# A change to a kernel

A Trainium2 kernel in raw Bass. Each change is traced through the code before it is run; then its result is given, and at the end why.

## The inputs

From the reference program:

~~~python
kernel_name = 'mk_gnn_ffn_d2_gnn_r16_5e4a3f'
~~~

The reference program's inputs, by name, type and shape:

~~~text
x: float32 [3125, 256]
src: int32 [53125]
dst: int32 [53125]
L0_gnn_Wl0: float32 [256, 512]
L0_gnn_bl0: float32 [512]
L0_gnn_Wr0: float32 [256, 512]
L0_gnn_gamma0: float32 [512]
L0_gnn_beta0: float32 [512]
L0_gnn_Wl1: float32 [512, 512]
L0_gnn_bl1: float32 [512]
L0_gnn_Wr1: float32 [512, 512]
L0_gnn_gamma1: float32 [512]
L0_gnn_beta1: float32 [512]
L0_gnn_Wl2: float32 [512, 256]
L0_gnn_bl2: float32 [256]
L0_gnn_Wr2: float32 [512, 256]
L0_gnn_gamma2: float32 [256]
L0_gnn_beta2: float32 [256]
L0_ffn_W_fx: float32 [256, 512]
L0_ffn_b_fx: float32 [512]
L0_ffn_W_x: float32 [256, 512]
L0_ffn_b_x: float32 [512]
L0_ffn_W_slice: float32 [64, 64]
L0_ffn_b_slice: float32 [64]
L0_ffn_W_q: float32 [64, 64]
L0_ffn_W_k: float32 [64, 64]
L0_ffn_W_v: float32 [64, 64]
L0_ffn_W_out: float32 [512, 256]
L0_ffn_b_out: float32 [256]
L0_ffn_temperature: float32 [1, 8, 1, 1]
L1_gnn_W1: float32 [256, 256]
L1_gnn_b1: float32 [256]
L1_gnn_W2: float32 [256, 256]
L1_gnn_b2: float32 [256]
L1_gnn_a: float32 [1]
L1_ffn_Wr: float32 [256, 8]
L1_ffn_br: float32 [8]
L1_ffn_ln_g: float32 [8, 256]
L1_ffn_ln_b: float32 [8, 256]
L1_ffn_W1: float32 [8, 256, 1024]
L1_ffn_b1: float32 [8, 1024]
L1_ffn_W2: float32 [8, 1024, 256]
L1_ffn_b2: float32 [8, 256]
~~~

## The kernel

This version passes the check below. Parts that the changes do not touch are left out, as marked.

~~~python
import concourse.bass as bass
from concourse import mybir
from contextlib import ExitStack, contextmanager
P = 128
N = 3125
EDGES = 53125
F = 256
HID = 512
T = -(-N // P)
TAIL = N - (T - 1) * P
BT = 5
NB = T // BT
# ... lines 13 to 18 left out
EC = -(-EDGES // P)
GQ = 8
GE = GQ * P
NG = EC // GQ
RW = 512
ER = EC * P // RW
# ... lines 25 to 30 stand in the diff
ZW = 2000
AHEAD = BT + 3
ASIZE = NB * P * AROW
EPS = 1e-5
LN_SCALE = 1024.0
BN_BOUND = 56.0
# ... lines 37 to 55 left out
ALU, ACT, AX = mybir.AluOpType, mybir.ActivationFunctionType, mybir.AxisListType
class Order:
    def __init__(self, eng, sem):
        self.eng, self.sem, self.base, self.n, self.turn, self.per = eng, sem, 0, 0, None, 0
    def mark(self, ins):
        ins.then_inc(self.sem, 1)
        self.n += 1
    def settle(self):
        if self.turn is None:
            self.eng.wait_ge(self.sem, self.base + self.n)
        else:
            self.eng.wait_ge(self.sem, self.turn * self.per + (self.base + self.n))
    @contextmanager
    def loop(self, count, per):
        self.base, self.n = self.base + self.n, 0
# ... lines 71 to 74 left out
        self.base, self.n, self.turn = self.base + count * per, 0, None
    @contextmanager
    def loop_from(self, first, end, per):
        self.base, self.n = self.base + self.n - first * per, 0
# ... lines 79 to 82 left out
        self.base, self.n, self.turn = self.base + end * per, 0, None
def build(nc, x, src, dst, w, out):
    ctx = ExitStack()
    with ctx:
# ... lines 87 to 94 left out
        at_flat = dram("at_counts", (ASIZE + GE * SPREAD, 1), fp16)
        odd_flat = dram("odd_counts", (ASIZE + GE * SPREAD, 1), fp16)
# ... lines 97 to 105 left out
        harena = sb("harena", [P, 12864])
# ... lines 107 to 116 left out
        ident = sb("ident", [P, P])
# ... lines 118 to 143 left out
        ps = ctx.enter_context(nc.psum_tensor("ps", [P, 8, 512], fp32))
# ... lines 145 to 147 left out
        turned = [runs(turned_rows16[:, s * BT * BC:(s + 1) * BT * BC], a=BT) for s in range(TURNS)]
        eint = harena[0:ER, 6432:6432 + 3 * RW].bitcast(i32).rearrange("p (a c) -> p a c", a=3)
        eflt = harena[0:ER, 7968:7968 + 4 * RW].rearrange("p (a c) -> p a c", a=4)
        ekeyT = harena[0:ER, 10016:10016 + RW]
        in_block = harena[0:ER, 11300:11300 + NR]
        row_group_i = harena[0:ER, 11310:11311].bitcast(i32)
# ... lines 154 to 160 stand in the diff
        weight_ps = ps[:, 4:8, :].rearrange("p k c -> p (k c)")[:, 0:2 * GE - P]
        krow = ring[:, 2752:2752 + LOOK * GE].rearrange("p (a c) -> p a c", a=LOOK)
        ejunk = [late[:, q * GE // 2:(q + 1) * GE // 2].bitcast(fp16) for q in range(6)] + [
            ring[:, 6848 + q * GE // 2:6848 + (q + 1) * GE // 2].bitcast(fp16) for q in range(GQ - 6)]
        ecount = ring[:, 7872:7872 + 4 * GQ].rearrange("p (a c) -> p a c", a=4)
        eshift = ring[:, 7904:7904 + 4 * GQ].rearrange("p (a c) -> p a c", a=4)
        eidx = harena[:, 10600:10600 + EC].bitcast(i32)
        evalue = harena[:, 11016:11016 + EC // 2].bitcast(fp16)
        etrash_i = ring[:, 8000:8000 + GQ].bitcast(i32)
        etrash = ring[:, 8008:8008 + GQ]
# ... lines 171 to 271 left out
        consts_ready, filled, edges_in, x_in, zero_ready, zeroed = map(sem, (
            "consts_ready", "filled", "edges_in", "x_in", "zero_ready", "zeroed"))
        fold_in, fold_pe, fold_dve = map(sem, ("fold_in", "fold_pe", "fold_dve"))
        keys_dve, key_stored = map(sem, ("keys_dve", "key_stored"))
        krow_in = [sem(f"krow_in{s}") for s in range(LOOK)]
        compared, idx_ready, even_added, odd_added, tables_summed = map(sem, ("compared", "idx_ready", "even_groups_added", "odd_groups_added", "tables_summed"))
# ... lines 278 to 281 left out
        dve_order, pool_order = sem("dve_order"), sem("pool_order")
# ... lines 283 to 351 left out
        def _(sp):
            sp.wait_ge(filled, 2)
            cut = (ER - 1) * RW
            for a, e in ((0, src), (1, dst)):
                for p0, p1 in ((0, 96), (96, ER - 1)):
                    sp.dma_start(eint[p0:p1, a, :], e[p0 * RW:p1 * RW].rearrange("(p c) -> p c", c=RW)).then_inc(edges_in, 16)
                sp.dma_start(eint[ER - 1:ER, a, 0:EDGES - cut], e[cut:EDGES].rearrange("(p c) -> p c", p=1)).then_inc(edges_in, 16)
            sp.dma_start(wx_in, w["L0_ffn_W_x"].rearrange("(d p) f -> p d f", p=P)).then_inc(fold_in, 16)
            sp.dma_start(wsl, w["L0_ffn_W_slice"]).then_inc(fold_in, 16)
            sp.dma_start(bxT, w["L0_ffn_b_x"].rearrange("(h c) -> c h", c=DH), allow_slow_non_contiguous=True).then_inc(fold_in, 16)
            sp.dma_start(temp_row, w["L0_ffn_temperature"].rearrange("a h b c -> a (h b c)")).then_inc(fold_in, 16)
            sp.dma_start(bsl_row, w["L0_ffn_b_slice"].rearrange("(a g) -> a g", a=1)).then_inc(fold_in, 16)
# ... lines 364 to 370 stand in the diff
            with sp.Fori(0, NG // LOOK - 1) as i:
# ... lines 372 to 378 stand in the diff
                    sp.wait_ge(chunk_used[q], done)
                    sp.dma_start(chunk_flat[q], table[:, bass.ds(b, 1), q * BT * BC:(q + 1) * BT * BC].rearrange("p o e -> p (o e)")).then_inc(chunk_in[q], 16)
            def released(k, b):
                landed = sp.value_load(release[:, k, b:b + 1], min_val=GROUP, max_val=NG * GROUP)
                sp.nop(nofuse=True)
                sp.wait_ge((even_added, odd_added)[k], landed)
                sp.nop(nofuse=True)
# ... lines 386 to 444 left out
            def load_rows(c, s):
                e = bass.ds(sp.value_load(ids[:, bass.ds(c, 1)], min_val=0, max_val=EXPERTS - 1), 1)
# ... lines 447 to 454 left out
            with sp.Fori(1, CHUNKS // 2) as g:
                for s in range(2):
                    sp.wait_ge(e_gelu, g * (2 * EK) + (s * EK - EK + 1))
                    sp.nop(nofuse=True)
                    e = load_rows(g * 2 + s, s)
                    sp.wait_ge(e_y, g * 2 + (s + 1))
                    sp.nop(nofuse=True)
                    load_second(e, s)
            sp.wait_ge(y_used, CHUNKS + 2)
            for b in range(0, NB, 2):
                r = slice(b * BC, min((b + 1) * BC, N))
# ... lines 466 to 468 left out
        def _(pool):
# ... lines 470 to 475 left out
            o.mark(nc.gpsimd.memset(ident[:, :], 0.0))
            o.mark(nc.gpsimd.memset(tri[:, :], 1.0))
            o.mark(nc.gpsimd.memset(rowmask[:, :], 1.0))
            o.mark(nc.gpsimd.memset(eweight, float(GE + 1)))
# ... lines 480 to 483 left out
            o.mark(nc.gpsimd.iota(trash_i.rearrange("p (a b) -> p a b", b=TR // P), pattern=[[0, SC * P // TR], [P, TR // P]], base=T * P + 1, channel_multiplier=1))
            o.mark(nc.gpsimd.iota(etrash_i, pattern=[[P * SPREAD, GQ]], base=ASIZE, channel_multiplier=SPREAD))
            o.settle()
            o.mark(nc.gpsimd.affine_select(out=ident[:, :], in_=ident[:, :], compare_op=ALU.not_equal, fill=1.0, base=0,
                                           pattern=[[-1, P]], channel_multiplier=1))
            o.mark(nc.gpsimd.affine_select(out=tri[:, :], in_=tri[:, :], compare_op=ALU.is_gt, fill=0.0, base=0,
# ... lines 490 to 495 stand in the diff
            o.mark(nc.gpsimd.affine_select(out=eweight, in_=eweight, compare_op=ALU.is_gt, fill=1.0, base=GE - P,
                                           pattern=[[-1, 2 * GE - P]], channel_multiplier=1))
# ... lines 498 to 517 stand in the diff
            pool.wait_ge(ent[0][5], NB * 4 + 1)
            pool.dma_start(wr2, w["L0_gnn_Wr1"].rearrange("(d p) f -> p d f", p=P)).then_inc(wr1_in, 16)
            pool.wait_ge(agg[0][1], NB * 4 + 5)
            pool.dma_start(wl2, w["L0_gnn_Wl1"].rearrange("(d p) f -> p d f", p=P)).then_inc(wl1_in, 16)
            pool.wait_ge(ent[1][5], NB * 8 + 1)
            pool.dma_start(wr3, w["L0_gnn_Wr2"].rearrange("(d p) f -> p d f", p=P)).then_inc(w2_in, 16)
            pool.dma_start(wl3, w["L0_gnn_Wl2"].rearrange("(d p) f -> p d f", p=P)).then_inc(w2_in, 16)
# ... lines 525 to 543 left out
            with pool.Fori(0, NB) as b:
                for i in range(BT):
                    r = bass.ds(b * BT + i, 1)
                    pool.wait_ge(f_rows, b * BT + (i + 1))
                    pool.nop(nofuse=True)
                    nc.gpsimd.tensor_tensor(xrows[:, r, :], xrows[:, r, :], bout.unsqueeze(1), ALU.add).then_inc(f_bias, 1)
                    pool.wait_ge(f_sw, b * BT + (i + 1))
                    pool.wait_ge(f_sum, b * BT + (i + 1))
                    pool.nop(nofuse=True)
# ... lines 553 to 563 left out
            for k in range(2):
                for b in range(NB):
                    tiles, j = slice(b * BT, (b + 1) * BT), slice(k * T + b * BT, k * T + (b + 1) * BT)
                    pool.wait_ge(r_hot, 2 * (k * NB + b + 1))
                    nc.gpsimd.tensor_tensor(hot_column[:, j, 1, :], hot_column[:, j, 1, :], gates[:, k, tiles].unsqueeze(2).to_broadcast([P, BT, SC]),
# ... lines 569 to 588 left out
        def _(act):
            def wait(s, value):
                act.wait_ge(s, value)
                if not isinstance(value, int):
                    act.nop(nofuse=True)
            for l in range(3):
                act.sem_inc(ent[l][1], 1)
                act.sem_inc(ent[l][4], 1)
                act.sem_inc(ent[l][6], 1 if l == 0 else 4)
            act.wait_ge(zero_ready, 1)
            def clear(table, b):
                act.dma_start(table[:, b, :].rearrange("p (k c) -> p k c", c=ZW), zeros16[:, 0:ZW].unsqueeze(1).to_broadcast([P, AROW // ZW, ZW])).then_inc(zeroed, 16)
            for flat in (at_flat, odd_flat):
# ... lines 602 to 607 stand in the diff
            act.dma_start(wr2[:, 0:2, :], w["L0_gnn_Wr0"].rearrange("(d p) f -> p d f", p=P)).then_inc(w0_in, 16)
            act.dma_start(wl2[:, 0:2, :], w["L0_gnn_Wl0"].rearrange("(d p) f -> p d f", p=P)).then_inc(w0_in, 16)
            for b in range(1, NB):
                act.wait_ge(zeroed, 32 * (b + 1))
                clear(at, b)
                clear(odd, b)
# ... lines 614 to 644 left out
            wait(zeroed, 2 * 16 * (NB + 1))
# ... lines 646 to 648 left out
            with act.Fori(0, NB) as b:
                for i in range(BT):
                    wait(rows, b * BT + (i + 1))
                    nc.scalar.activation(hh[:, bass.ds(b * BT + i, 1), :], urow[:, i:i + 1, :], ACT.Copy, scale=LN_SCALE).then_inc(hi, 1)
                wait(tps, b + 2)
                wait(rps, b * 4 + 1)
                nc.scalar.activation(feat[:, 0:2, :], ps[:, 0:4, :].rearrange("p (f k) c -> p f (k c)", f=2)[:, :, 0:BC], ACT.Copy).then_inc(tcopied, 1)
# ... lines 656 to 682 left out
            for l in (1, 2):
# ... lines 684 to 688 left out
                def high_rows(b, tiles):
                    for i in tiles:
                        wait(tps, b * BT + (i + 2))
                        t = bass.ds(b * BT + i, 1)
                        if l == 1:
                            nc.scalar.activation(hh[:, t, :], ps[:, i % 4:i % 4 + 1, :], ACT.Copy, scale=scale_of(1)[:, 0:1]).then_inc(hi, 1)
                        else:
                            nc.scalar.activation(halves(F)[0][:, t, :], ps[:, i % 4:i % 4 + 1, 0:F], ACT.Copy, scale=scale_of(2)[:, 0:1]).then_inc(hi, 1)
# ... lines 697 to 710 left out
                if l == 1:
                    turn_adjacency(0, NB + 3)
                    wait(c_sum, 1)
                    nc.scalar.activation(w3norm, ps[:, 7, SCOL - 1:SCOL], ACT.Sqrt, scale=float(HID)).then_inc(c_norm, 1)
# ... lines 715 to 728 left out
            def transposed_copy(b, i, tps, tcp, bank, columns, base=0):
                wait(tps, b * BT + (base + BT + i + 1))
                nc.scalar.activation(columns, ps[:, bank, 0:F].rearrange("p (f c) -> p f c", f=2), ACT.Copy).then_inc(tcp, 1)
            def f_copy(t, i):
                wait(f_tps, t + 1)
                nc.scalar.activation(feat[:, 0:2, i * P:(i + 1) * P], ps[:, 7, 0:F].rearrange("p (f c) -> p f c", f=2), ACT.Copy).then_inc(f_tcp, 1)
# ... lines 735 to 737 left out
            def f_weights(t, i):
                wait(f_used, t + (BT + 1))
                nc.scalar.activation(tfeat[:, :, bass.ds(t * P, P)], ps[:, 2 + i % 2, :].rearrange("p (k c) -> p k c", k=4), ACT.Copy).then_inc(f_swc, 1)
            three_stages(act.Fori(1, NB), f_copy, f_exps, f_weights)
            wait(c_square, 4)
            nc.scalar.activation(wnorm, wsquare, ACT.Sqrt, scale=float(F)).then_inc(c_norm, 1)
            wait(f_dve, 6)
            nc.scalar.activation(att, att, ACT.Exp, scale=DH ** -0.5).then_inc(f_act, 1)
            def block_sqrt(b):
                wait(ln_var, 6 + b)
                tiles = slice(b * BT, b * BT + BT)
                nc.scalar.activation(ln_s[:, tiles], ln_r[:, tiles], ACT.Sqrt).then_inc(ln_std, 1)
            _, c_tps, c_tcp, c_xps, c_high, _ = conv
            def conv_copy(t, i, k):
                wait(c_tps, t + (k * T + BT + 1))
                nc.scalar.activation(feat[:, 0:2, i * P:(i + 1) * P], turn_out(k, i).rearrange("p (f c) -> p f c", f=2), ACT.Copy).then_inc(c_tcp, 1)
            def conv_high(t, i, k):
                wait(c_xps, t + (k * T + 1))
                nc.scalar.activation(conv_halves[0][0][:, bass.ds(t, 1), 0:F], product_out(k, i).unsqueeze(1), ACT.Copy, scale=scale_of(3 + k)[:, 0:1]).then_inc(c_high, 1)
# ... lines 757 to 762 left out
            def edge_high(c):
                wait(c_ones, 2)
                with act.Fori(0, NB) as b:
                    for i in range(BT):
                        wait(c_deg, b * BT + (c // 2 * T + i + 1))
                        nc.scalar.activation(conv_halves[1][0][:, bass.ds(b * BT + i, 1), 0:F], ps[:, i, 0:F].unsqueeze(1),
                                             ACT.Copy, scale=rdeg[:, i:i + 1]).then_inc(c_hi, 1)
# ... lines 770 to 796 left out
            nc.scalar.activation(evec, ps[:, 6, 0:96], ACT.Copy).then_inc(r_act, 1)
# ... lines 798 to 805 left out
            for b in range(1, NB, 2):
                r = slice(b * BC, min((b + 1) * BC, N))
                act.dma_start(out[r, :], x_sum[r, :]).then_inc(out_stored, 16)
        @block.vector
        def _(dve):
# ... lines 811 to 818 left out
            def step(ins):
                o.mark(ins)
                o.settle()
# ... lines 822 to 824 left out
            o.settle()
            step(V.tensor_scalar(eflt[:, 3, :], eflt[:, 1, :], float(BC), None, ALU.is_ge))
            for k in range(2, NB):
                step(V.scalar_tensor_tensor(out=eflt[:, 3, :], in0=eflt[:, 1, :], scalar=float(k * BC), in1=eflt[:, 3, :], op0=ALU.is_ge, op1=ALU.add))
            o.mark(V.tensor_reduce(row_block, eflt[:, 3, :], AX.X, ALU.max))
            step(V.tensor_scalar(ekeyT, eflt[:, 0, :], float(AROW), None, ALU.mult))
            step(V.scalar_tensor_tensor(out=ekeyT, in0=eflt[:, 2, :], scalar=float(BC - P * AROW), in1=ekeyT, op0=ALU.mult, op1=ALU.add))
            step(V.scalar_tensor_tensor(out=ekeyT, in0=eflt[:, 3, :], scalar=float(P * AROW - BC), in1=ekeyT, op0=ALU.mult, op1=ALU.add))
            V.tensor_tensor(ekeyT, ekeyT, eflt[:, 1, :], ALU.add).then_inc(keys_dve, 1)
# ... lines 834 to 841 stand in the diff
                                   ekey.rearrange("p (g q) -> p g q", q=GQ), ALU.subtract))
            step(V.tensor_copy(weight_ps, eweight))
            def fold_weights():
# ... lines 845 to 856 stand in the diff
                for d in range(2):
                    V.tensor_tensor(wxs[:, d, :].rearrange("p (h g) -> p h g", h=HEADS), ps[:, 1 + d, :].rearrange("p (h g) -> p h g", h=HEADS),
                                    rtemp.unsqueeze(2).to_broadcast([P, HEADS, G]), ALU.mult).then_inc(fold_dve, 1)
                dve.wait_ge(fold_dve, 6)
                o.mark(V.tensor_tensor(slice_bias[:, :].rearrange("p (h g) -> p h g", h=HEADS), bias_raw.rearrange("p (h g) -> p h g", h=HEADS),
                                       rtemp[0:1, :].unsqueeze(2).to_broadcast([1, HEADS, G]), ALU.mult))
            def norm_variance(tiles):
# ... lines 864 to 868 left out
                o.settle()
# ... lines 870 to 873 left out
            def row_stats(t):
                dve.nop(nofuse=True)
                r = bass.ds(t, 1)
                o.mark(V.bn_stats(ln_st[:, r, :].rearrange("p o s -> p (o s)"), xrows[:, r, :].rearrange("p o c -> p (o c)")))
            def layernorm_stats(k):
                o.settle()
                norm_variance(slice(0, T))
# ... lines 881 to 885 left out
            def half_scale(k, cols):
                V.tensor_reduce(scale_of(k)[:, 2:3], amax[:, 0:cols], AX.X, ALU.max).then_inc(sc_col, 1)
                scale_power(k)
                scale_back(k)
            def scale_power(k):
                dve.wait_ge(sc_row, k)
                step(V.tensor_reduce(sc1[:, 0:1], ps[0:1, 7, SCOL:SCOL + P], AX.X, ALU.max))
# ... lines 893 to 899 left out
            def bn_bound(l):
                o.mark(V.scalar_tensor_tensor(out=amax[:, 0:4], in0=vec[l][:, 1, :], scalar=-1.0, in1=vec[l][:, 1, :], op0=ALU.mult, op1=ALU.max))
                o.mark(V.scalar_tensor_tensor(out=amax[:, 4:8], in0=vec[l][:, 2, :], scalar=-1.0, in1=vec[l][:, 2, :], op0=ALU.mult, op1=ALU.max))
                o.settle()
                step(V.scalar_tensor_tensor(out=amax[:, 0:4], in0=amax[:, 0:4], scalar=BN_BOUND, in1=amax[:, 4:8], op0=ALU.mult, op1=ALU.add))
            def block_releases():
                o.mark(V.tensor_copy(row_group, row_group_i))
                o.settle()
                step(V.scalar_tensor_tensor(out=eflt[:, 3, :], in0=eflt[:, 1, :], scalar=float((NB - 1) * BC + HB), in1=eflt[:, 3, :], op0=ALU.is_ge, op1=ALU.add))
                for b in range(NR):
                    o.mark(V.scalar_tensor_tensor(out=ejunk[0][0:ER, 0:RW].rearrange("p (a c) -> p a c", a=RQ), in0=eflt[:, 3, :].rearrange("p (a c) -> p a c", a=RQ),
                                                  scalar=float(b), in1=ones[0:ER, :].unsqueeze(1).to_broadcast([ER, RQ, P]), op0=ALU.is_equal, op1=ALU.mult,
                                                  accum_out=in_block[:, b:b + 1]))
# ... lines 913 to 921 stand in the diff
                step(V.tensor_scalar(odd_groups, groups, 1, None, ALU.arith_shift_right))
                step(V.tensor_tensor(release[:, 0, :], groups, odd_groups, ALU.subtract))
                V.tensor_scalar(release[:, 0:2, :], release[:, 0:2, :], GROUP, None, ALU.mult).then_inc(keys_dve, 1)
                dve.wait_ge(keys_dve, 5)
            def edges_of(i, ahead, groups=range(LOOK)):
                for s in groups:
                    dve.wait_ge(krow_in[s], i * 16 + (16 * ahead + 16))
                    g = i * (LOOK * GQ) + (ahead * LOOK + s) * GQ
                    for q in range(GQ):
                        ins = V.scalar_tensor_tensor(out=ejunk[q], in0=krow[:, s, :], scalar=ekey[:, bass.ds(g + q, 1)], in1=weight_ps[:, GE - P - q * P:2 * GE - P - q * P],
                                                     op0=ALU.is_equal, op1=ALU.mult, accum_out=ecount[:, s, q:q + 1])
                    ins.then_inc(compared, 1)
                    four = bass.ds(g, GQ)
                    dve.wait_ge(compared, i * LOOK + (ahead * LOOK + s + 1))
# ... lines 936 to 946 stand in the diff
                row_stats(t)
            layernorm_stats(1)
            o.settle()
            block_releases()
            rows, hi, lo, tps, tcopied, rps, rdone = ent[0]
            hh, hl = halves(F)
            with o.loop_from(1, NB + 1, 2 * LOOK) as i:
# ... lines 954 to 958 left out
                edges_of(i, 1)
# ... lines 960 to 964 left out
            with o.loop_from(NB + 2, NG // LOOK, 2 * LOOK) as i:
                edges_of(i, 0)
            for l in range(3):
# ... lines 968 to 973 left out
                def column_aggregate(fo):
                    o.settle()
# ... lines 976 to 984 left out
                def aggregated(b, width, between=nothing_between):
                    if l == 0:
# ... lines 987 to 989 left out
                        dve.nop(nofuse=True)
                        own = deginv[:, b * BC:min((b + 1) * BC, N)]
                        if b == NB - 1:
                            o.mark(V.memset(deginv[:, N:], 0.0))
                            o.settle()
# ... lines 995 to 1034 left out
                def aggregated_half(h):
# ... lines 1036 to 1040 left out
                    if h == 1:
                        o.mark(V.memset(deginv[:, N:], 0.0))
                        o.settle()
# ... lines 1044 to 1083 left out
                elif l == 1:
# ... lines 1085 to 1087 left out
                    V.scalar_tensor_tensor(out=feat[:, :, :].rearrange("p a b -> p (a b)")[:, 0:1024], in0=wr[:, 1024:2048], scalar=1.0, in1=wr[:, 1024:2048],
                                           op0=ALU.mult, op1=ALU.mult, accum_out=w3square).then_inc(c_square, 1)
# ... lines 1090 to 1161 left out
            def f_shift(t, i):
# ... lines 1163 to 1166 left out
                V.tensor_tensor(logit[:, s, :].rearrange(H8, h=HEADS), logit[:, s, :].rearrange(H8, h=HEADS),
                                hmax[:, s, :].unsqueeze(2).to_broadcast([P, HEADS, G]), ALU.subtract).then_inc(f_sub, 1)
# ... lines 1169 to 1197 left out
            for k, part in enumerate((qT, kT, vS)):
                V.tensor_copy(part, ps[0:DH, 1 + k, :]).then_inc(f_dve, 1)
            dve.wait_ge(c_sum, 2)
            V.tensor_reduce(wsquare, ps[:, 4, :].rearrange("p (k c) -> p k c", k=2), AX.X, ALU.max).then_inc(c_square, 1)
# ... lines 1202 to 1205 left out
            V.tensor_tensor(a4, lg4, hmax[0:DH, 0, :].unsqueeze(2).to_broadcast([DH, HEADS, G]), ALU.subtract).then_inc(f_dve, 1)
# ... lines 1207 to 1209 left out
            V.tensor_tensor(a4, a4, hrec[0:DH, 0, :].unsqueeze(2).to_broadcast([DH, HEADS, G]), ALU.mult).then_inc(f_dve, 1)
# ... lines 1211 to 1326 left out
            def take_logits(t0, n):
                here = lgt[:, bass.ds(t0, BT), :]
                dve.wait_ge(r_lg, n)
                dve.nop(nofuse=True)
                V.tensor_copy(here, ps[:, 7, 0:BT * EXPERTS].rearrange("p (t e) -> p t e", t=BT)).then_inc(r_lgc, 1)
            def router_picks(t0, n):
                blk = bass.ds(t0, BT)
                here = lgt[:, blk, :]
# ... lines 1335 to 1368 left out
            for e in range(EXPERTS):
                o.mark(V.memset(rank[:, e:e + 1], float(EXPERTS - e)))
            o.mark(V.memset(unit_seg, 1.0))
            o.settle()
            o.mark(V.memset(unit_seg[:, 0:1], 0.0))
            o.mark(V.memset(unit_seg[:, EXPERTS:EXPERTS + 1], 0.0))
            o.settle()
# ... lines 1376 to 1413 left out
            o.mark(V.tensor_scalar(pair_limit, pair_end, float(CAP), None, ALU.mult))
            o.mark(V.tensor_scalar(spill, unit_end[:, 2 * EXPERTS - 1:2 * EXPERTS], float(P), None, ALU.mult))
            o.settle()
            o.mark(V.tensor_scalar(pair_base, pair_start, float(CAP), None, ALU.mult))
            o.mark(V.tensor_scalar(spilled, pair_limit, float(PAIRED), spill, ALU.is_ge, ALU.mult))
            o.mark(V.scalar_tensor_tensor(out=single_shift, in0=single_start, scalar=float(P), in1=pair_limit, op0=ALU.mult, op1=ALU.subtract))
            o.settle()
            o.mark(V.scalar_tensor_tensor(out=single_shift, in0=single_shift, scalar=float(PAIRED), in1=spilled, op0=ALU.add, op1=ALU.subtract))
            step(V.tensor_tensor(plc, plc, pair_base.unsqueeze(2).to_broadcast([P, EXPERTS, T]), ALU.add))
            step(V.tensor_tensor(plc, plc, ps[:, 4, 0:T * EXPERTS].rearrange("p (t e) -> p e t", e=EXPERTS), ALU.add))
            beyond = pri.rearrange("p t e -> p (t e)").rearrange("p (e t) -> p e t", e=EXPERTS)
            o.mark(V.tensor_tensor(beyond, plc, pair_limit.unsqueeze(2).to_broadcast([P, EXPERTS, T]), ALU.is_ge))
            o.mark(V.tensor_scalar(cnt, plc, float(PAIRED), spill, ALU.is_ge, ALU.mult))
            o.settle()
            o.mark(V.tensor_tensor(beyond, beyond, single_shift.unsqueeze(2).to_broadcast([P, EXPERTS, T]), ALU.mult))
# ... lines 1429 to 1431 left out
            o.mark(V.tensor_tensor(passed, chunk_no.unsqueeze(2).to_broadcast([1, CHUNKS, EXPERTS]),
                                   pair_end[0:1, :].unsqueeze(1).to_broadcast([1, CHUNKS, EXPERTS]), ALU.is_ge))
            step(V.tensor_scalar(single_past, single_no, unit_end[0:1, 2 * EXPERTS - 1:2 * EXPERTS], None, ALU.subtract))
            o.mark(V.tensor_tensor(past_single, single_no.unsqueeze(2).to_broadcast(every), single_end[0:1, :].unsqueeze(1).to_broadcast(every), ALU.is_ge))
            o.mark(V.tensor_scalar(single_far, single_past, 0.0, float(CHUNKS), ALU.is_lt, ALU.mult))
            step(V.tensor_scalar(single_half, single_past, 1.0 / CT, float(PAIRS), ALU.mult, ALU.add))
            step(V.tensor_tensor(single_half, single_half, single_far, ALU.add))
            step(V.tensor_tensor(of_single, single_half.unsqueeze(2).to_broadcast(every), pair_end[0:1, :].unsqueeze(1).to_broadcast(every), ALU.is_ge))
            step(V.tensor_tensor(of_single, of_single, past_single, ALU.mult))
            step(V.tensor_reduce(chunk_of, passed, AX.X, ALU.add))
            V.tensor_scalar(ids, chunk_of, float(EXPERTS - 1), None, ALU.min).then_inc(r_dve, 1)
            step(V.tensor_scalar(past, rowmask[:, T - 1:T], -float(SLOTS), float(SLOTS), ALU.mult, ALU.add))
            for k, sel in enumerate((sel1, sel2)):
                step(V.tensor_tensor(pri, sel, plc.rearrange("p e t -> p t e"), ALU.mult))
                step(V.tensor_reduce(slot_at[:, k, :], pri, AX.X, ALU.add))
# ... lines 1447 to 1449 left out
            o.settle()
# ... lines 1451 to 1453 left out
            for k in range(2):
                for b in range(NB):
                    tiles, j = slice(b * BT, (b + 1) * BT), slice(k * T + b * BT, k * T + (b + 1) * BT)
                    o.mark(V.tensor_tensor(hot_column[:, j, 1, :], lane[:, 0:SC].unsqueeze(1).to_broadcast([P, BT, SC]),
                                           slot_column[:, j].unsqueeze(2).to_broadcast([P, BT, SC]), ALU.is_equal))
                    V.tensor_tensor(hot_lane[:, j, :], lane[:, :].unsqueeze(1).to_broadcast([P, BT, P]),
                                    slot_lane[:, j].unsqueeze(2).to_broadcast([P, BT, P]), ALU.is_equal).then_inc(r_hot, 1)
                    o.settle()
                    V.tensor_tensor(hot_column[:, j, 0, :], hot_column[:, j, 1, :], node_no[:, tiles].unsqueeze(2).to_broadcast([P, BT, SC]), ALU.mult).then_inc(r_hot, 1)
# ... lines 1463 to 1466 left out
            step(V.tensor_scalar(slot_pad, slot_node, 0.0, None, ALU.is_equal))
# ... lines 1468 to 1476 left out
            def chunk_out(c, s, unit, k):
# ... lines 1478 to 1480 left out
                V.tensor_tensor(rows, ps[:, 4 + s, 0:k * F].rearrange("p (i c) -> p i c", i=k), b2e[s].unsqueeze(1).to_broadcast([P, k, F]), ALU.add).then_inc(e_b, 1)
                dve.wait_ge(e_b, c + 1)
                V.tensor_tensor(rows, rows, slot_gate[:, bass.ds(unit, k)].unsqueeze(2).to_broadcast([P, k, F]), ALU.mult).then_inc(e_y, 1)
# ... lines 1484 to 1494 left out
        def _(pe):
            M = nc.tensor.matmul
# ... lines 1497 to 1499 left out
                pe.sem_inc(ent[l][5], 1)
            for l in range(3):
                pe.sem_inc(agg[l][1], 1)
            pe.wait_ge(consts_ready, 1)
            pe.wait_ge(keys_dve, 1)
            for q in range(RQ):
# ... lines 1506 to 1513 stand in the diff
                    ins = nc.tensor.transpose(ps[0:DH, n // 4, (n % 4) * P:(n % 4 + 1) * P], wx_in[:, d, h * DH:(h + 1) * DH], ident[:, :])
            ins.then_inc(fold_pe, 1)
            pe.wait_ge(fold_dve, 2)
            M(ps[:, 0, 0:HEADS], ones[0:1, :], rtemp[0:1, :], start=True, stop=True).then_inc(fold_pe, 1)
            for d in range(2):
                for h in range(HEADS):
                    M(ps[:, 1 + d, h * G:(h + 1) * G], wxT[:, h, d * P:(d + 1) * P], wsl, start=True, stop=True)
            for h in range(HEADS):
                ins = M(ps[0:1, 3, h * G:(h + 1) * G], bxT[:, h:h + 1], wsl, start=True, stop=True)
            ins.then_inc(fold_pe, 1)
            def products(b):
                rps, rdone = ent[0][5:7]
                for fo in range(4):
                    k = 2 * (fo % 2)
                    pe.wait_ge(rdone, b * 4 + (fo if fo >= 2 else 1))
                    for h in range(2):
                        for d in range(2):
                            ins = M(ps[:, k + h, 0:HB], wr2[:, d, fo * P:(fo + 1) * P], feat[:, d, h * HB:(h + 1) * HB], start=(d == 0), stop=(d == 1))
                    ins.then_inc(rps, 1)
            def half_products(l, b, h, weights, c=HB):
                nfo = DIMS[l][1]
                rps, rdone = ent[l][5:7]
                for fo in range(nfo):
                    n = h * nfo + fo
                    pe.wait_ge(rdone, b * (2 * nfo) + (n + 1))
                    for d in range(4):
                        ins = M(ps[:, 4 + n % 4, 0:c], weights[:, d, fo * P:(fo + 1) * P], feat[:, d, h * HB:h * HB + c], start=(d == 0), stop=(d == 3))
# ... lines 1541 to 1553 left out
            nc.tensor.transpose(ps[0:NR, 0, 0:ER], in_block, ident[0:ER, 0:ER]).then_inc(fold_pe, 1)
            pe.wait_ge(keys_dve, 4)
            M(ps[0:1, 0, P:P + NR], last_group, ident[0:NR, 0:NR], start=True, stop=True).then_inc(fold_pe, 1)
# ... lines 1557 to 1560 left out
            with pe.Fori(0, NB) as b:
                pe.wait_ge(rows, b * BT + BT)
                pe.wait_ge(ent[0][6], b * 4 + 1)
                for i in range(BT):
                    for f in range(2):
                        c = i * P
                        ins = nc.tensor.transpose(ps[:, 2 * f + c // 512, c % 512:c % 512 + P], urow[:, i, f * P:(f + 1) * P], ident[:, :])
# ... lines 1568 to 1572 left out
            def aggregate(l, b, k, width, last=HB, between=nothing_between):
# ... lines 1574 to 1577 left out
                for q in range(NB):
# ... lines 1579 to 1583 left out
                    for s, f in (sorted(order, key=lambda sf: sf[1]) if q in (0, NB - 1) else order):
                        t = q * BT + s
                        if l == 0 and f == 0:
                            if t == 0:
                                pe.wait_ge(degdone, b + 1)
                            if s == 0:
                                for j in range(BT):
                                    for h, c in ((0, HB), (1, last)):
                                        ins = M(ps[:, 4 + h, 0:c], ones16[:, :], chunk[q][:, j, h * HB:h * HB + c],
# ... lines 1593 to 1597 left out
                        for part in (hh, hl):
                            for h, c in ((0, HB), (1, last)):
                                ins = M(ps[:, 2 * f + h, 0:c], part[:, t, (2 * k + f) * P:(2 * k + f + 1) * P], chunk[q][:, s, h * HB:h * HB + c],
                                        start=(t == 0 and part is hh), stop=(t == T - 1 and part is hl))
# ... lines 1602 to 1605 left out
            def mean_products(l, b, nfi, nfo):
# ... lines 1607 to 1610 left out
                for fo in range(nfo):
                    pe.wait_ge(odone, b * nfo + (fo if fo >= 2 else 1))
                    k = 4 + 2 * (fo % 2)
                    for h in range(2):
                        for d in range(nfi):
                            ins = M(ps[:, k + h, 0:HB], wl2[:, d, fo * P:(fo + 1) * P], feat[:, d, h * HB:(h + 1) * HB],
                                    start=(d == 0), stop=(d == nfi - 1))
                    ins.then_inc(ops, 1)
            def scale_across(k):
                pe.wait_ge(sc_col, k)
                M(ps[0:1, 7, SCOL:SCOL + P], scale_of(k)[:, 2:3], ident[:, :], start=True, stop=True).then_inc(sc_row, 1)
            def scale_spread(k):
                pe.wait_ge(sc_pow, k)
                M(ps[:, 7, SCOL + P:SCOL + P + 1], ones[0:1, :], sc1[:, 2:3], start=True, stop=True).then_inc(sc_all, 1)
# ... lines 1625 to 1635 left out
            def aggregate_half(h):
# ... lines 1637 to 1641 left out
                for q in range(NB):
                    pe.wait_ge(tables_summed, b * NB + h * NB + (q + 1))
                    own = chunk[q][:, :, h * HB:h * HB + c]
                    for j in range(BT):
                        ins = M(ps[:, 4 + h, 0:c], ones16[:, :], own[:, j, :], start=(q + j == 0), stop=(q * BT + j == T - 1))
# ... lines 1647 to 1689 left out
            def next_square(q):
                if q == 1:
                    pe.wait_ge(w2_in, 32)
                    pe.wait_ge(c_square, 1)
                    M(ps[:, 7, SCOL - 1:SCOL], ones[:, :], w3square, start=True, stop=True).then_inc(c_sum, 1)
# ... lines 1695 to 1734 left out
            M(ps[:, 0, :], ones[0:1, :], slice_bias[:, :], start=True, stop=True).then_inc(f_lg, 1)
# ... lines 1736 to 1758 left out
            M(ps[0:DH, 6, :], ones[:, 0:DH], weight_sum, start=True, stop=True).then_inc(f_pe, 1)
# ... lines 1760 to 1895 left out
            nc.tensor.transpose(ps[:, 6, 0:96], evec_in, ident[0:96, 0:96]).then_inc(r_pe, 1)
# ... lines 1897 to 1899 left out
            M(ps[:, 5, 0:T * EXPERTS], ones[:, :], flat, start=True, stop=True).then_inc(r_pe, 1)
# ... lines 1901 to 1963 left out
~~~

## The check

Each version is built for the chip and then run in the instruction-level simulator with its race detector on. The run must end, and the outputs must be finite and agree with the reference within bounds. A version can fail by a data race, a semaphore race, a deadlock, NaN or inf, wrong values, a read of memory that it has not written, or a refusal by the build. The simulator fills memory that was never written with NaN and refuses most reads of bytes that still belong to an earlier tile.

## Change 1, to the kernel above

~~~diff
--- before.py
+++ after.py
@@ -25,6 +25,9 @@
 RQ = RW // P
 LOOK = 4
 FIRST_GROUPS = 8
+EARLY = 2
+PAIR = 2
+PARTS = GQ // PAIR
 GROUP = GQ * 16
 AROW = T * BC
 SPREAD = 64
@@ -154,7 +157,8 @@
         row_group = harena[0:ER, 11311:11312]
         last_group = harena[0:NR, 11312:11313]
         release = harena[0:1, 11320:11320 + 4 * NR].bitcast(i32).rearrange("p (a b) -> p a b", a=4)
-        row_block, first_block = harena[0:ER, 11313:11314], harena[0:1, 11314:11315]
+        row_block, first_block = harena[0:ER, 11313:11314], harena[0:1, 11314:11316]
+        first_rows = harena[0:ER, 0:2 * P].rearrange("p (r c) -> p r c", r=2)
         ekey = ring[:, 0:EC]
         espare = ring[:, EC:2 * EC]
         eweight = ring[:, 832:832 + 2 * GE - P]
@@ -364,7 +368,7 @@
             sp.wait_ge(keys_dve, 1)
             sp.dma_start(key_rows.rearrange("(p c) -> p c", c=RW), ekeyT).then_inc(key_stored, 16)
             sp.wait_ge(key_stored, 16)
-            for s in range(LOOK):
+            for s in range(1, LOOK):
                 sp.dma_start(krow[:, s, :], key_rows[s * GE:(s + 1) * GE].partition_broadcast(P)).then_inc(krow_in[s], 16)
             sp.dma_start(xrows[:, 0:T - 1, :], x[0:(T - 1) * P, :].rearrange("(t p) d -> p t d", p=P)).then_inc(x_in, 16)
             sp.dma_start(xrows[0:TAIL, T - 1, :], x[(T - 1) * P:N, :]).then_inc(x_in, 16)
@@ -372,7 +376,7 @@
                 for s in range(LOOK):
                     sp.wait_ge(compared, LOOK * i + (s + 1))
                     sp.dma_start(krow[:, s, :], key_rows[bass.ds(i * (LOOK * GE) + (s + LOOK) * GE, GE)].partition_broadcast(P)).then_inc(krow_in[s], 16)
-            sp.wait_ge(idx_ready, NG)
+            sp.wait_ge(idx_ready, NG + EARLY * (PARTS - 1))
             sp.wait_ge(keys_dve, 5)
             def load_chunks(table, b, done):
                 for q in range(NB):
@@ -490,6 +494,7 @@
                                            pattern=[[1, P]], channel_multiplier=-1))
             o.mark(nc.gpsimd.affine_select(out=rowmask[:, T - 1:T], in_=rowmask[:, T - 1:T], compare_op=ALU.is_gt, fill=0.0,
                                            base=TAIL, pattern=[[0, 1]], channel_multiplier=-1))
+            o.mark(nc.gpsimd.tensor_copy(first_rows, ident[0:ER, 0:2].unsqueeze(2).to_broadcast([ER, 2, P])))
             o.mark(nc.gpsimd.tensor_copy(lane[:, :], const_i))
             o.mark(nc.gpsimd.tensor_copy(node_no[:, :], node_i))
             o.mark(nc.gpsimd.tensor_copy(trash_row[:, :], trash_i))
@@ -498,20 +503,27 @@
             o.settle()
             nc.gpsimd.tensor_copy(ident16[:, :], ident[:, :]).then_inc(consts_ready, 1)
             def add_group(g, table, added):
-                pool.wait_ge(idx_ready, g + 1)
+                if g >= EARLY:
+                    pool.wait_ge(idx_ready, g + 1 + EARLY * (PARTS - 1))
                 if g >= 2:
                     pool.wait_ge(added, g // 2 * GROUP)
-                for c in range(g * GQ, (g + 1) * GQ):
+                for q in range(GQ):
+                    if g < EARLY and q % PAIR == 0:
+                        pool.wait_ge(idx_ready, g * PARTS + q // PAIR + 1)
+                    c = g * GQ + q
                     nc.gpsimd.indirect_dma_start(
                         out=table, out_offset=bass.IndirectOffsetOnAxis(ap=eidx[:, c:c + 1], axis=0),
                         in_=evalue[:, c:c + 1], in_offset=None, compute_op=ALU.add).then_inc(added, 16)
+            def blocks_cleared(k):
+                cleared = pool.value_load(release[:, 3, k:k + 1], min_val=64, max_val=64 + 32 * (NB - 1))
+                pool.nop(nofuse=True)
+                pool.wait_ge(zeroed, cleared)
+                pool.nop(nofuse=True)
             pool.wait_ge(idx_ready, 1)
-            cleared = pool.value_load(release[:, 3, 0:1], min_val=64, max_val=64 + 32 * (NB - 1))
-            pool.nop(nofuse=True)
-            pool.wait_ge(zeroed, cleared)
-            pool.nop(nofuse=True)
             for g in range(0, NG, 2):
-                if g == FIRST_GROUPS:
+                if g in (0, FIRST_GROUPS):
+                    blocks_cleared(g // FIRST_GROUPS)
+                if g == 2 * FIRST_GROUPS:
                     pool.wait_ge(zeroed, 32 * (NB + 1))
                 add_group(g, at_flat, even_added)
                 add_group(g + 1, odd_flat, odd_added)
@@ -602,6 +614,8 @@
                 act.dma_start(flat[ASIZE:ASIZE + GE * SPREAD, :].rearrange("(p n) a -> p (n a)", p=P), zeros16[:, 0:GE * SPREAD // P]).then_inc(zeroed, 16)
             clear(at, 0)
             clear(odd, 0)
+            act.wait_ge(fold_pe, 2)
+            nc.scalar.activation(krow[:, 0, :], ps[:, 2:4, :].rearrange("p k c -> p (k c)"), ACT.Copy).then_inc(krow_in[0], 16)
             for l in range(3):
                 for k, name in enumerate(("bl", "gamma", "beta")):
                     act.dma_start(vec[l][:, k, 0:DIMS[l][1]], w[f"L0_gnn_{name}{l}"].rearrange("(f p) -> p f", p=P), allow_slow_non_contiguous=True).then_inc(w0_in, 16)
@@ -834,8 +848,10 @@
             dve.wait_ge(consts_ready, 1)
             step(V.tensor_copy(etrash, etrash_i))
             dve.wait_ge(fold_pe, 1)
-            step(V.tensor_reduce(first_block, ps[0:1, 1, 0:2 * FIRST_GROUPS], AX.X, ALU.max))
-            step(V.tensor_scalar(release[:, 3, 0:1], first_block, 32.0, 64.0, ALU.mult, ALU.add))
+            for k in range(2):
+                o.mark(V.tensor_reduce(first_block[:, k:k + 1], ps[0:1, 1, 0:2 * FIRST_GROUPS * (k + 1)], AX.X, ALU.max))
+            o.settle()
+            step(V.tensor_scalar(release[:, 3, 0:2], first_block, 32.0, 64.0, ALU.mult, ALU.add))
             V.tensor_copy(ekey.rearrange("p (r a) -> p a r", a=RQ), ps[:, 0, 0:EC].rearrange("p (a r) -> p a r", a=RQ)).then_inc(keys_dve, 1)
             dve.wait_ge(keys_dve, 2)
             o.mark(V.tensor_tensor(espare.rearrange("p (g q) -> p g q", q=GQ), etrash.unsqueeze(1).to_broadcast([P, NG, GQ]),
@@ -845,12 +861,12 @@
                 dve.wait_ge(fold_in, 16 * 5)
                 step(V.tensor_scalar(temp_row, temp_row, 0.1, 5.0, ALU.max, ALU.min))
                 V.reciprocal(rtemp[0:1, :], temp_row).then_inc(fold_dve, 1)
-                dve.wait_ge(fold_pe, 2)
+                dve.wait_ge(fold_pe, 3)
                 V.tensor_copy(wxT.rearrange("p h d -> p (h d)"), ps[0:DH, 0:4, :].rearrange("p k c -> p (k c)")).then_inc(fold_dve, 1)
             def fold_products():
-                dve.wait_ge(fold_pe, 3)
+                dve.wait_ge(fold_pe, 4)
                 V.tensor_copy(rtemp, ps[:, 0, 0:HEADS]).then_inc(fold_dve, 1)
-                dve.wait_ge(fold_pe, 4)
+                dve.wait_ge(fold_pe, 5)
                 dve.wait_ge(fold_dve, 3)
                 V.tensor_tensor(bias_raw.rearrange("p (h g) -> p h g", h=HEADS), ps[0:1, 3, :].rearrange("p (h g) -> p h g", h=HEADS),
                                 bsl_row.unsqueeze(1).to_broadcast([1, HEADS, G]), ALU.add).then_inc(fold_dve, 1)
@@ -913,9 +929,9 @@
                     o.settle()
                 step(V.tensor_scalar(in_block, in_block, 0.5, None, ALU.is_ge))
                 V.tensor_scalar(in_block, in_block, row_group, None, ALU.mult).then_inc(keys_dve, 1)
-                dve.wait_ge(fold_pe, 5)
+                dve.wait_ge(fold_pe, 6)
                 V.tensor_reduce(last_group, ps[0:NR, 0, 0:ER], AX.X, ALU.max).then_inc(keys_dve, 1)
-                dve.wait_ge(fold_pe, 6)
+                dve.wait_ge(fold_pe, 7)
                 groups, odd_groups = release[:, 2, :], release[:, 1, :]
                 step(V.tensor_scalar(groups, ps[0:1, 0, P:P + NR], float(GE - RW), float(2 * GE), ALU.add, ALU.max))
                 step(V.tensor_scalar(groups, groups, GE.bit_length() - 1, None, ALU.arith_shift_right))
@@ -936,11 +952,27 @@
                     step(V.scalar_tensor_tensor(out=eshift[:, s, :], in0=ecount[:, s, :], scalar=float(GE + 1), in1=espare[:, four], op0=ALU.is_ge, op1=ALU.mult))
                     o.mark(V.tensor_scalar(evalue[:, four], ecount[:, s, :], float(GE), None, ALU.min))
                     V.tensor_tensor(eidx[:, four], eshift[:, s, :], ekey[:, four], ALU.add).then_inc(idx_ready, 1)
-            edges_of(0, 0, range(0, 1))
+            def edges_in_parts(g):
+                dve.wait_ge(krow_in[g], 16)
+                for n in range(PARTS):
+                    for q in range(n * PAIR, (n + 1) * PAIR):
+                        ins = V.scalar_tensor_tensor(out=ejunk[q], in0=krow[:, g, :], scalar=ekey[:, g * GQ + q:g * GQ + q + 1], in1=weight_ps[:, GE - P - q * P:2 * GE - P - q * P],
+                                                     op0=ALU.is_equal, op1=ALU.mult, accum_out=ecount[:, g, q:q + 1])
+                    if n < PARTS - 1:
+                        step(ins)
+                    else:
+                        ins.then_inc(compared, 1)
+                        dve.wait_ge(compared, g + 1)
+                    part, here = slice(n * PAIR, (n + 1) * PAIR), slice(g * GQ + n * PAIR, g * GQ + (n + 1) * PAIR)
+                    step(V.scalar_tensor_tensor(out=eshift[:, g, part], in0=ecount[:, g, part], scalar=float(GE + 1), in1=espare[:, here], op0=ALU.is_ge, op1=ALU.mult))
+                    o.mark(V.tensor_scalar(evalue[:, here], ecount[:, g, part], float(GE), None, ALU.min))
+                    V.tensor_tensor(eidx[:, here], eshift[:, g, part], ekey[:, here], ALU.add).then_inc(idx_ready, 1)
+            for g in range(EARLY):
+                edges_in_parts(g)
+            edges_of(0, 0, range(2, 3))
             fold_weights()
-            edges_of(0, 0, range(1, 2))
+            edges_of(0, 0, range(3, LOOK))
             fold_products()
-            edges_of(0, 0, range(2, LOOK))
             edges_of(0, 1)
             dve.wait_ge(x_in, 32)
             with o.loop(T, 1) as t:
@@ -1506,8 +1538,12 @@
                 nc.tensor.transpose(ps[:, 0, q * ER:(q + 1) * ER], ekeyT[:, q * P:(q + 1) * P], ident[0:ER, 0:ER])
             ins = nc.tensor.transpose(ps[0:1, 1, 0:ER], row_block, ident[0:ER, 0:ER])
             ins.then_inc(fold_pe, 1)
+            for r in range(2):
+                ins = M(ps[:, 2 + r, :], first_rows[:, r, :], ekeyT, start=True, stop=True)
+            ins.then_inc(fold_pe, 1)
             pe.wait_ge(fold_in, 16 * 5)
             pe.wait_ge(keys_dve, 2)
+            pe.wait_ge(krow_in[0], 16)
             for h in range(HEADS):
                 for d in range(2):
                     n = 2 * h + d
~~~

### Trace

1. The diff, in order.
- Constants: `EARLY = 2`, `PAIR = 2`, `PARTS = 4`.
- `first_block` grows to harena columns 11314 to 11315; `first_rows` names harena columns 0 to 255 on ER partitions.
- SP: the load of `krow[:, 0, :]` is dropped; the final `idx_ready` wait becomes `NG + 6`.
- Pool setup: a `tensor_copy` from `ident` into `first_rows`.
- Pool adds: waits per pair for groups 0 and 1, a shifted count after that, and `blocks_cleared(0/1)` at g = 0 and 8.
- ACT: waits `fold_pe` 2, copies banks 2 and 3 into `krow[:, 0, :]`, adds 16 to `krow_in[0]`.
- DVE: two reductions into `first_block`, `release[:, 3, 0:2]`, and `fold_pe` waits from 2 on raised by one.
- DVE edges: `edges_in_parts(0..1)`, then groups 2 and 3 around the folds.
- PE: two matmuls into banks 2 and 3, one more `fold_pe` increment, a wait on `krow_in[0]`.

2. Sizes. T = 25, NB = 5, EC = 416, ER = 416*128/512 = 104, GE = 1024, NG = 52, RW = 512. Group 0 is keys 0 to 1023, which is rows 0 and 1 of `ekeyT`. `first_rows[p, r, c] = ident[p, r]`, so the matmul gives `ekeyT[r, n]` on all 128 partitions. Each output is 512 fp32, one bank. The copy flattens banks 2 and 3 to 1024 columns in the right order. Are the values exact? Keys stay below ASIZE = 10,240,000, under 2^24, and the products are by 1 and 0. All 104 rows were already read by SP's store into `key_rows`, so no new unwritten input appears in `ekeyT`.

3. `fold_pe` numbers. PE increments: 1 key transposes, 2 new matmuls, 3 weight transposes, 4 temperature broadcast, 5 products, 6 `in_block` transpose, 7 `last_group`. DVE waits 1, 3, 4, 5, 6, 7 and ACT waits 2. These agree.

4. PSUM banks. After `fold_pe` 1 DVE reads banks 0 and 1 while PE writes banks 2 and 3: different banks. ACT reads 2 and 3 after `fold_pe` 2. Would PE overwrite them with the `wx_in` transposes, which use banks 0 to 3? `pe.wait_ge(krow_in[0], 16)` stands before them and ACT's increment is on the copy itself. `keys_dve` 2 covers banks 0 and 1. `weight_ps` is banks 4 to 7, so comparisons on DVE do not meet the fold work.

5. `krow_in[0]` now has two producers. ACT's 16 comes first. SP's first reload waits `compared >= 1`, which DVE raises only after waiting `krow_in[0] >= 16`. DVE's later waits of 32, 48 and on still count one load each, and PE's wait for 16 can be met only by ACT. The Trainium skill's "DMA: Bandwidth & Descriptors" does ask that a DMA's semaphore be 0 at its first DMA use, and here it is 16. Whether the build or simulator enforces that is not shown; a small risk remains.

6. Is there a cycle? ACT waits for PE's second increment; PE needs `consts_ready` from Pool and `keys_dve` 1. Pool reaches `consts_ready` before any `idx_ready` wait. DVE reaches `keys_dve` 1 before it needs `krow_in[0]`. ACT has issued its first clears by then. No printed wait closes a circle.

7. `idx_ready`. Group 0 gives 1 to 4, group 1 gives 5 to 8, group 2 gives 9. Pool: g = 0, q = 0, 2, 4, 6 waits 1 to 4; g = 1 waits 5 to 8; g = 2 waits 2+1+6 = 9; g = 51 waits 58. SP waits 58. `evalue` is written by the DVE instruction ahead of the incrementing one, as in the unchanged `edges_of`.

8. `edges_in_parts` by hand. g = 0, n = 0: q = 0 and 1, `step(ins)` settles, then `eshift` is stepped, `evalue` marked, `eidx` increments. At n = 3 the last comparison raises `compared` to 1 and DVE waits for 1. g = 1 makes 2; then `edges_of` makes 3 and 4 against waits of `s + 1`. `ejunk[q]` reuse by g = 1 follows a wait on `compared`. Each `ecount` part is read after its settle.

9. Clear counts. Groups 0 to 7 are rows 0 to 15, and groups 0 to 15 rows 0 to 31: slices `0:16` and `0:32`. The value is 64 + 32*block, at most 192 = `32 * (NB + 1)`. Both reductions are settled before the `tensor_scalar` reads them. `release` row 3 is written before any `idx_ready`, and the later GROUP multiply touches rows 0 and 1 only.

10. The new Pool copy. The order on Pool is: memset `ident`, other fills, `o.settle()`, `affine_select` on `ident`, on `tri`, on `rowmask`, then `tensor_copy(first_rows, ident[0:ER, 0:2]...)`. Who writes the diagonal of `ident`? The `affine_select` three instructions earlier, and it is only marked. What wait lies between it and the copy? None: the next `o.settle()` stands after the `eweight` select. The neighbouring copies `lane`, `node_no` and `trash_row` read iota results from before the first settle. The other reader of the finished `ident`, the copy into `ident16`, sits after the second settle.

11. Could engine order close it? "GPSIMD Engine Reference" in the Trainium skill says completion does not hold back the next Pool instruction; its stated stale read concerns partitions written by a different core. Here source and destination share partitions, so each core reads its own writes, and silicon may well return the right data. That is not a semaphore ordering, though. The unchanged code settles even between `memset(ident)` and its in-place `affine_select`, equally core-local and with many instructions between. A detector that needs an edge for same-engine read after write would see none here for `ident[0:104, 0:2]`.

12. Later readers of `first_rows`. PE waits `consts_ready`, which follows the second settle, so the PE read is ordered. What else lies in harena columns 0 to 255 at this time is in left-out lines; `hh` probably lives there, but it is written after the fold. This stays open, and a clash would also be a race.

13. Weighing. Counts, banks, values and waits on the new path agree. The one access with no closing line is Pool's read of `ident` right after its `affine_select` without a settle, present on every schedule and met early in the run. The forecast is a reported data race on `ident`. The doubt is whether the detector accepts Pool program order; next comes the semaphore of step 5.

Verdict before the run: it fails with a data race (chance of passing: 27 in 100).

### Result

The version failed with a data race.

~~~text
RaceCondition: Single-core race (core 0)
READ(ident) without proper synchronization with prior op WRITE(ident) which is Pool instruction #19, but this READ is only synchronized with Pool instructions through #18.
Prior Instruction I-827 :  PL TensorScalarAffineSelect out=[dt.float32@ident_set:[[128, 128], [1, 128]]] in=[R[Pool_val_1065353216_828], dt.float32@ident_set:[[128, 128], [1, 128]]] base=0 pattern=[[-1, 128]] channel_multiplier=1 compare_op=AluOpType.not_equal fill_value=nan  update:S[pool_order]++1
Current Instruction I-832 :  PL TensorCopy out=[dt.float32@harena_set:[[12864, 104], [1, 256]]] in=[dt.float32@ident_set:[[128, 104], [1, 2], [0, 128]]]  update:S[pool_order]++1
~~~

## Trying a fix

Step 10 found this fault. The message's WRITE(ident), Pool instruction #19, is the `not_equal` `affine_select`; its TensorCopy into `harena` columns 0 to 255 is `first_rows`, ordered only through #18. A settle must stand between them, and `consts_ready` must still cover `first_rows` for PE.

~~~diff
--- before.py
+++ after.py
@@ -495,5 +495,4 @@
             o.mark(nc.gpsimd.affine_select(out=rowmask[:, T - 1:T], in_=rowmask[:, T - 1:T], compare_op=ALU.is_gt, fill=0.0,
                                            base=TAIL, pattern=[[0, 1]], channel_multiplier=-1))
-            o.mark(nc.gpsimd.tensor_copy(first_rows, ident[0:ER, 0:2].unsqueeze(2).to_broadcast([ER, 2, P])))
             o.mark(nc.gpsimd.tensor_copy(lane[:, :], const_i))
             o.mark(nc.gpsimd.tensor_copy(node_no[:, :], node_i))
@@ -501,4 +500,6 @@
             o.mark(nc.gpsimd.affine_select(out=eweight, in_=eweight, compare_op=ALU.is_gt, fill=1.0, base=GE - P,
                                            pattern=[[-1, 2 * GE - P]], channel_multiplier=1))
+            o.settle()
+            o.mark(nc.gpsimd.tensor_copy(first_rows, ident[0:ER, 0:2].unsqueeze(2).to_broadcast([ER, 2, P])))
             o.settle()
             nc.gpsimd.tensor_copy(ident16[:, :], ident[:, :]).then_inc(consts_ready, 1)
~~~

The existing settle now orders the `affine_select` before the `first_rows` copy, and the added settle completes that copy before `consts_ready` can rise, so PE reads finished rows. `Order` counts the same marks, so its later waits stay right. No wait cycle is added. The run stopped early, so a clash in `harena` columns 0 to 255, or a fault from the shared `krow_in[0]`, may still be hidden; passing is more likely than not. Chance of passing: 68 in 100.

The patched version passed the check.

The run confirms that the patched version passes; it was not run on a chip. Moving the copy below the existing settle cures the fault for the check. The added settle is more order than the race called for: `ident16` reads only `ident`, and its later `consts_ready` increment likely covers `first_rows`, as `eidx` covers the marked `evalue` in `edges_of`.

## Why change 1 failed

The deciding rule, as the message shows: for the check, Pool issue order does not order a read after a write; a wait or an explicit drain has to. Before the change, the finished `ident` was first read on Pool by the `ident16` copy, after the second settle, so the marked select needed no wait of its own.

A chip is likely unharmed (not run). Both operands start at partition 0, so the same core writes and reads each partition, and the stale read in the Trainium skill's "GPSIMD Engine Reference" concerns a different core.

On a chip. Only the checker objects to this; by the code and the pages no harm to the result on a chip follows (not run).

The trace in hindsight. The forecast was right. Steps 10 and 11 decided it; step 13 left open whether Pool program order would be accepted. One false sentence, in step 8: "Each `ecount` part is read after its settle". The last part, q = 6 and 7, is read after `dve.wait_ge(compared, g + 1)`, which still orders it. The patched version keeps the ACT increment of `krow_in[0]` (step 5) and harena columns 0 to 255 for `first_rows` (step 12), so both doubts are closed for the checker, not for a chip; the copy itself now stands later. ASIZE = 10,240,000 in step 2 rests on `BC`, whose definition is left out; step 12's remark on `hh` was a guess.

To carry over. When an instruction is inserted among instructions of one engine that are only marked, find the last write of each input and check that a settle or wait stands between. Here `trash_i` was written before the previous settle, so its copy was safe; the writes of `const_i` and `node_i` are in left-out lines.
